# A change to a kernel

A Trainium2 kernel in raw Bass. Each change is traced through the code before it is run; then its result is given, and at the end why.

## The inputs

From the reference program:

~~~python
kernel_name = 'mk_decoder_preln_d1_seqx_r8_c416c8'
~~~

The reference program's inputs, by name, type and shape:

~~~text
x: float32 [64, 64, 128]
ctx_1024: float32 [64, 64, 128]
mask_BxSxS2_if1: int32 [64, 64, 64]
L0_attn_wq: float32 [128, 128]
L0_attn_bq: float32 [128]
L0_attn_wk: float32 [128, 128]
L0_attn_bk: float32 [128]
L0_attn_wv: float32 [128, 128]
L0_attn_bv: float32 [128]
L0_attn_wo: float32 [128, 128]
L0_attn_bo: float32 [128]
L0_xattn_qw: float32 [128, 128]
L0_xattn_qb: float32 [128]
L0_xattn_kw: float32 [128, 128]
L0_xattn_kb: float32 [128]
L0_xattn_vw: float32 [128, 128]
L0_xattn_vb: float32 [128]
L0_xattn_ow: float32 [128, 128]
L0_xattn_ob: float32 [128]
L0_ffn_centroids: float32 [8, 128]
L0_ffn_ln_g: float32 [8, 128]
L0_ffn_ln_b: float32 [8, 128]
L0_ffn_w1: float32 [8, 512, 128]
L0_ffn_b1: float32 [8, 512]
L0_ffn_w2: float32 [8, 128, 512]
L0_ffn_b2: float32 [8, 128]
~~~

## The kernel

This version passes the check below. Parts that the changes do not touch are left out, as marked.

~~~python
import concourse.bass as bass
from concourse import mybir
from contextlib import ExitStack
B, S, D, H = 64, 64, 128, 16
HD = D // H
E, F = 8, 512
P = 128
T = B * S
NT = T // P
CHUNK = 512
UNITS = CHUNK // P
SEQS = CHUNK // S
NCH = T // CHUNK
# ... lines 14 to 18 left out
FT = 40
FU = 10
RING = 5
# ... lines 22 to 27 stand in the diff
C_ID, C_TRI, C_COS, C_SIN = 0, 128, 256, 320
# ... lines 29 to 35 stand in the diff
                  w1t, w2t, b1c, b2, out):
    f32, f16, bf16, i32 = mybir.dt.float32, mybir.dt.float16, mybir.dt.bfloat16, mybir.dt.int32
    ALU, ACT, AX = mybir.AluOpType, mybir.ActivationFunctionType, mybir.AxisListType
    es = ExitStack()
    with es:
        def sb(name, shape, dt=f32):
# ... lines 42 to 49 stand in the diff
        negid = sb("negid", [P, P], bf16)
        idb = sb("idb", [P, P], bf16)
        dupid = [sb(f"dupid{b}", [P, 2, S], bf16) for b in range(2)]
        sel16 = sb("sel16", [P, 2, 2, GROUPS, STK], f16)
        ones = sb("ones", [P, P])
        minus_half = sb("minus_half", [P, UNITS])
        eps_col = sb("eps_col", [P, UNITS])
# ... lines 57 to 65 left out
        wpack = sb("wpack", [P, E, WCOLS])
# ... lines 67 to 83 left out
        spare_pool = sb("spare_pool", [P, FU])
# ... lines 85 to 95 left out
        on = sb("on", [P, H, HD])
# ... lines 97 to 99 left out
        def late_sb(i, *dims):
            size = 1
            for d in dims:
                size *= d
# ... lines 104 to 112 stand in the diff
        r2 = sb("r2", [P, UNITS])
# ... lines 114 to 138 stand in the diff
        hT = [late_sb(i, FC, P) for i in range(2)]
        yt = [late_sb(2, D + 1) for i in range(RING)]
        bank = [es.enter_context(nc.psum_tensor(f"bank{i}", [P, 512], f32)) for i in range(8)]
        bankA, bankB, bankO, bankY, bankP = bank[0:2], bank[2:4], bank[4], bank[5], bank[6:8]
        w_in, x_in, c_in = sem("w_in"), [sem("x_in0"), sem("x_in1")], [sem("c_in0"), sem("c_in1")]
        m_in, madd_ok = [sem("m_in0"), sem("m_in1")], sem("madd_ok")
        ffw_in, w1_in = sem("ffw_in"), sem("w1_in")
        sel_zero = sem("sel_zero")
        setup_dve, setup_pool = sem("setup_dve"), sem("setup_pool")
        v9_zero, v9_ok = sem("v9_zero"), sem("v9_ok")
        bo_mm, bo_done = sem("bo_mm"), sem("bo_done")
        spare, ln_own, ln_stats, rstd_own, rstd_ok = sem("spare"), sem("ln_own"), sem("ln_stats"), sem("rstd_own"), sem("rstd_ok")
        xn_ok, xb_ok = sem("xn_ok"), sem("xb_ok")
        p_mm, p_read = sem("p_mm"), [sem("p_read0"), sem("p_read1")]
        rope_ok, hi_ok, lo_ok = sem("rope_ok"), sem("hi_ok"), sem("lo_ok")
        kbd_ok = sem("kbd_ok")
        a_mm, mx_ok, b_mm, exp_ok, pv_mm = sem("a_mm"), sem("mx_ok"), sem("b_mm"), sem("exp_ok"), sem("pv_mm")
        rden_ok, on_ok, ot_mm, ot_ok, wo_mm, res_ok = (sem("rden_ok"), sem("on_ok"), sem("ot_mm"), sem("ot_ok"),
                                                       sem("wo_mm"), sem("res_ok"))
        b1_mm, b1_ok = sem("b1_mm"), sem("b1_ok")
# ... lines 159 to 174 stand in the diff
        START = 1
# ... lines 176 to 182 stand in the diff
        CROSS_ITEMS = [n for step in STEPS_CROSS for part in step for n in part]
        def items(k):
            return SELF_ITEMS if k % PH < 2 else CROSS_ITEMS
        def step_items(k, u, when):
            return (STEPS_SELF if k % PH < 2 else STEPS_CROSS)[u][when]
# ... lines 188 to 194 stand in the diff
        def place(k, item):
            return sum(len(items(j)) for j in range(k)) + items(k).index(item)
        def pbank(k, item):
            return place(k, item) % 2
        def written(it, k, item):
            return it * BODY_USES + (place(k, item) + 1)
        def earlier_read(it, k, item):
            return it * (BODY_USES // 2) + place(k, item) // 2
        def read_out(it, k, item):
            return it * (BODY_USES // 2) + (place(k, item) // 2 + 1)
        block = es.enter_context(nc.Block())
        @block.sync
        def _(sp):
# ... lines 208 to 233 left out
            for e in range(E):
                sp.dma_start(wpack[:, e, F:2 * F].rearrange("p (c d) -> p c d", c=FC),
                             w2t[e, :, :].rearrange("(c p) d -> p c d", p=P)).then_inc(ffw_in, 16)
                sp.dma_start(wpack[:, e, 2 * F + FC:WCOLS], b2[e:e + 1, :].to_broadcast([P, D])).then_inc(ffw_in, 16)
            with sp.Fori(0, ITERS - 1) as it:
                for k in range(2):
                    row = ((it + 1) * 2 + k) * CHUNK
                    sp.wait_ge(xn_ok, it * PH + (k + 3))
                    load_x(row, k)
                    sp.wait_ge(p_mm, written(it, k + 2, "C"))
                    load_ctx(row, k + 2)
                    sp.wait_ge(madd_ok, it * 2 + (k + 1))
# ... lines 246 to 256 stand in the diff
                sp.dma_start(wb[r][:, :], wflat[:, bass.ds(col, WCOLS)]).then_inc(wb_in[r], 16)
            def next_tiles(i, last):
                for j in range(FU):
                    sp.wait_ge(y_ok, i * FU + (j + 1 + Y0))
# ... lines 261 to 264 left out
            with sp.Fori(0, FT // FU - 1) as i:
                next_tiles(i, False)
            next_tiles(FT // FU - 1, True)
# ... lines 268 to 274 stand in the diff
                sp.dma_start(out[c * CHUNK:(c + 1) * CHUNK, :].rearrange("(u p) d -> p u d", p=P),
                             x2[:, 4 * c:4 * c + 4, :]).then_inc(out_done, 16)
            sp.wait_ge(out_done, 16 * (NT // 4))
# ... lines 278 to 286 stand in the diff
                        pe.wait_ge(p_mm, written(it, k, name) - 1)
                        pe.sem_inc(p_mm, 1)
                    return
                par, bk = k % 2, bankP[pbank(k, name)]
                if place(k, name) > 1 or k > 0:
                    pe.wait_ge(p_read[pbank(k, name)], earlier_read(it, k, name))
# ... lines 293 to 302 left out
                elif name[0] == "S":
                    part, g = "KQ".index(name[1]), int(name[2])
# ... lines 305 to 318 left out
                    last = nc.tensor.matmul(bk[:, :].rearrange("p (b s) -> p b s", b=SEQS), w[:, wi, :], (xnT if name[0] == "Q" else src)[:, :, 0, :], start=True, stop=True)
                last.then_inc(p_mm, 1)
            UB = PH * UNITS
            def bank_for(it, k, name):
                kk, nm = finish_place(it, k, name)
                pe.wait_ge(p_read[pbank(kk, nm)], earlier_read(it, kk, nm))
                return bankP[pbank(kk, nm)]
            def transpose_rows(it, k):
                bk = bank_for(it, k, "L")
                pe.wait_ge(xl_ok, finished(it, k))
                for u in range(UNITS):
                    last = nc.tensor.transpose(bk[:, u * P:(u + 1) * P], xl[:, u, :], ident)
                last.then_inc(p_mm, 1)
            def affinity(it, k):
                bk = bank_for(it, k, "A")
                kl, nl = finish_place(it, k, "L")
                pe.wait_ge(p_read[pbank(kl, nl)], read_out(it, kl, nl))
# ... lines 336 to 341 stand in the diff
                    pe.wait_ge(madd_ok, it * 2 + (k - 1))
                if u < 2:
                    pe.wait_ge(kbd_ok, it * (PH * 2) + (2 * k + u + 1))
                if u == 0:
                    for name in ("SQ2", "SQ3"):
                        pe.wait_ge(p_read[pbank(k, name)], read_out(it, k, name))
# ... lines 348 to 362 left out
            def scores_t(it, k, u, b):
                par = k % 2
# ... lines 365 to 426 left out
            def phase(it, k, last=False):
                for u in range(UNITS):
# ... lines 429 to 438 left out
                        item(it, k + 1, name)
                    if ahead or u < UNITS - 1:
# ... lines 441 to 449 stand in the diff
                        item(it, k + 1, name)
            phase(0, 0)
            with pe.Fori(0, ITERS - 1) as it:
                for k in range(1, PH + 1):
                    phase(it, k)
            for k in range(1, PH):
                phase(ITERS - 1, k, k == PH - 1)
            out_transpose(ITERS - 1, PH - 1, UNITS - 1)
# ... lines 458 to 467 stand in the diff
            def up_t(i, j):
                pe.wait_ge(xt_in[j % RING], i * (FU // RING * 16) + (j // RING + 1) * 16)
                pe.wait_ge(xtT_ok, i * FU + (j - 1 + XT0))
                nc.tensor.transpose(bankA[j % 2][:, 0:P], xt[j % RING][:, 0:D], ident).then_inc(xtT_mm, 1)
# ... lines 472 to 504 left out
        def _(act):
# ... lines 506 to 527 left out
            def values(it, k, name):
# ... lines 529 to 533 left out
                for t in range(2):
                    half = slice(t * S, (t + 1) * S)
                    ins = nc.scalar.activation(v9[k % 2][half, 4 * j:4 * j + 4, :, t, 0:HD], src[half, :, :, t, :], ACT.Copy)
                ins.then_inc(p_read[pbank(k, name)], 1)
            def stack(it, k, name):
                bk, g = bankP[pbank(k, name)], int(name[2])
# ... lines 540 to 542 left out
            def copy_rows_t(it, k):
                kk, nm = finish_place(it, k, "L")
# ... lines 545 to 551 left out
            def prepare(it, k, names):
                for name in names:
# ... lines 554 to 563 left out
                    elif name in ("V0", "V1"):
                        values(it, k, name)
            act.wait_ge(bo_mm, 1)
            nc.scalar.activation(bo_eff[:, :, :].rearrange("p a d -> p (a d)"), bankY[:, 0:2 * P], ACT.Copy).then_inc(bo_done, 1)
# ... lines 568 to 577 stand in the diff
                    ahead = not last
                    exps(it, k, u, 0)
                    if ahead and u == 2:
                        prepare(it, k + 1, ["K"])
# ... lines 582 to 593 left out
            with act.Fori(0, ITERS - 1) as it:
                for k in range(1, PH + 1):
                    phase(it, k)
            for k in range(1, PH):
# ... lines 598 to 604 stand in the diff
                if j > 0:
                    act.wait_ge(h_mm, i * FU + (j - 1 + START))
                nc.scalar.activation(xtT[j % 2][:, :], bankA[j % 2][:, 0:P], ACT.Copy).then_inc(xtT_ok, 1)
            def hidden_act(i, j):
                act.wait_ge(h_mm, i * FU + (j + 1 + START))
                act.wait_ge(y_mm, i * FU + (j - 1 + Y0))
                for c in range(2):
                    ins = nc.scalar.activation(hT[j % 2][:, c, :], bankB[j % 2][:, c * P:(c + 1) * P], ACT.Relu,
# ... lines 613 to 624 left out
        def _(dve):
            UB = PH * UNITS
            for s in (on_ok, res_ok):
                dve.sem_inc(s, START)
# ... lines 629 to 631 left out
            for i in range(2):
                for t in range(2):
                    ins = nc.vector.memset(v9[i][t * S:(t + 1) * S, :, :, t, HD], 1.0)
            ins.then_inc(v9_ok, 1)
# ... lines 636 to 641 stand in the diff
                for t in range(2):
                    nc.vector.tensor_copy(dupid[b][:, t, :], cst[:, C_ID + b * S:C_ID + (b + 1) * S]).then_inc(setup_dve, 1)
            dve.wait_ge(sel_zero, 1)
            for part, blocks in enumerate((((0, 2), (1,)), ((0, 1), (2,)))):
                for hl in range(2):
                    for blk in blocks[hl]:
                        ins = nc.vector.tensor_copy(sel16[:, part, hl, :, 32 * blk:32 * blk + 32],
                                                    ident.rearrange("p (g r) -> p g r", g=GROUPS))
            ins.then_inc(setup_dve, 1)
            def rows(k, u):
                return (xin if k % PH < 2 else x1)[k % 2][:, u, :]
            def row_stats(it, k, u):
# ... lines 654 to 658 left out
                ins = nc.vector.bn_stats(stats[:, u, :], rows(k, u))
                if u == UNITS - 1:
                    ins.then_inc(ln_own, 1)
            def moments(it, k):
                dve.wait_ge(ln_own, it * PH + (k + 1))
                nc.vector.memset(scratch[:, 0:1], 0.0).then_inc(spare, 1)
                for u in range(UNITS):
                    ins = nc.vector.bn_aggr(mv[:, u, :], stats[:, u, :])
                ins.then_inc(ln_stats, 1)
            def norm(it, k):
# ... lines 669 to 671 left out
                for u in range(UNITS):
                    ins = nc.vector.tensor_scalar(xn[:, u, :], rows(k, u), mv[:, u, 0:1], rstd[:, u:u + 1], ALU.subtract, ALU.mult)
# ... lines 674 to 721 left out
                nc.vector.tensor_copy((ks if name[1] == "K" else qs[k % 2])[:, g, :], bk[0:STK, :])\
# ... lines 723 to 744 left out
            def out_stats(it, k, u):
                dve.wait_ge(res_ok, it * UB + (k * UNITS + u + 1 + START))
                nc.vector.memset(scratch[:, 1:2], 0.0).then_inc(spare, 1)
                ins = nc.vector.bn_stats(stat3[:, u, :], x2[:, bass.ds(it * (2 * UNITS) + ((k % 2) * UNITS + u), 1), :]
# ... lines 749 to 751 left out
            def out_moments(it, k):
                dve.wait_ge(mv3_own, finished(it, k))
                nc.vector.memset(scratch[:, 2:3], 0.0).then_inc(spare, 1)
                for u in range(UNITS):
                    ins = nc.vector.bn_aggr(mv3[:, u, :], stat3[:, u, :])
                ins.then_inc(mv3_ok, 1)
            def third_norm(it, k):
                dve.wait_ge(b1_mm, 1)
                dve.wait_ge(scaled, 1)
                dve.wait_ge(xhat_ok, finished(it, k) - 1 + START)
                dve.wait_ge(base_ok, finished(it, k) - 1 + START)
                dve.wait_ge(r_ok, finished(it, k))
                for u in range(UNITS):
                    ins = nc.vector.tensor_scalar(xl[:, u, :], x2[:, bass.ds(it * (2 * UNITS) + ((k - 3) * UNITS + u), 1), :]
# ... lines 766 to 777 stand in the diff
                else:
                    out_stats(it, pk, pu)
            def phase(it, k, last=False, more=True):
                for u in range(UNITS):
                    ahead = not last
# ... lines 783 to 788 stand in the diff
                        rotate(it, k + 1, "Qr")
                    if ahead and u == UNITS - 1:
# ... lines 791 to 796 stand in the diff
                        moments(it, k + 1)
                    normalise(it, k, u)
                    if k > 2 and u == 0:
# ... lines 800 to 807 stand in the diff
                        if u == 1 and (k + 1) % PH < 2:
                            rotate(it, k + 1, "K")
                            rotate(it, k + 1, "Kr")
                        if u == 1 and (k + 1) % PH > 1:
                            mask_terms(it, k + 1)
                        if u == 2 and (k + 2) % PH < 2 and more:
                            for v in range(UNITS):
# ... lines 815 to 820 stand in the diff
            with dve.Fori(0, ITERS - 1) as it:
                for k in range(1, PH + 1):
                    phase(it, k)
            for k in range(1, PH):
                phase(ITERS - 1, k, k == PH - 1, False)
            copy_out_t(ITERS - 1, PH - 1, UNITS - 1)
            residual(ITERS - 1, PH - 1, UNITS - 1)
# ... lines 828 to 872 stand in the diff
            dve.wait_ge(sig_ok, 1)
            chained(nc.vector.tensor_scalar(amax[:, :], alpha[:, :], 1.0, None, ALU.add))
            chained(nc.vector.reciprocal(alpha[:, :], amax[:, :]))
            dve.sem_inc(relu_dve, Y0)
            dve.sem_inc(y_ok, Y0)
            def hidden(i, j):
                dve.wait_ge(h_mm, i * FU + (j + 1 + START))
                dve.wait_ge(y_mm, i * FU + (j - 1 + Y0))
                for c in range(2, FC):
                    ins = nc.vector.tensor_scalar(hT[j % 2][:, c, :], bankP[j % 2][:, (c - 2) * P:(c - 1) * P],
# ... lines 883 to 898 left out
            with dve.Fori(1, FT // FU - 1) as i:
                tiles(i, False, False)
            tiles(FT // FU - 1, False, True)
# ... lines 902 to 908 stand in the diff
            UB = PH * UNITS
            pool.sem_inc(base_ok, START)
            nc.gpsimd.memset(minus_half[:, :], -0.5)
            nc.gpsimd.memset(eps_col[:, :], EPS)
# ... lines 913 to 929 stand in the diff
                pool.wait_ge(ln_stats, it * PH + (k + 1))
                if k > 0:
                    pool.wait_ge(xn_ok, it * PH + k)
                nc.gpsimd.tensor_tensor(ve[:, :], mv[:, :, 1], eps_col[:, :], ALU.add).then_inc(rstd_own, 1)
# ... lines 934 to 960 left out
            def deviations(it, k):
                count = [(k - 3) * 5]
                def chained(ins):
                    count[0] += 1
                    ins.then_inc(r_own, 1)
                    pool.wait_ge(r_own, it * 10 + count[0])
                pool.wait_ge(mv3_ok, finished(it, k))
# ... lines 968 to 970 left out
                chained(nc.gpsimd.tensor_tensor(rtmp[:, :], rtmp[:, :], mv3[:, :, 1], ALU.mult))
                chained(nc.gpsimd.tensor_tensor(rtmp[:, :], rtmp[:, :], eps_col[:, :], ALU.add))
                pool.wait_ge(xhat_ok, finished(it, k) - 1 + START)
                nc.gpsimd.tensor_tensor(r2[:, :], rtmp[:, :], minus_half[:, :], ALU.pow).then_inc(r_ok, 1)
            def add_rows(it, k):
# ... lines 976 to 981 stand in the diff
                if k > 2:
                    deviations(it, k)
                if not last:
                    low(it, k + 1, 0)
# ... lines 986 to 994 stand in the diff
            for k in range(1, PH):
# ... lines 996 to 1007 stand in the diff
                    nc.gpsimd.tensor_tensor(spare_pool[:, j:j + 1], eps_col[:, 0:1], eps_col[:, 0:1], ALU.add).then_inc(yt_taken, 1)
                    pool.indirect_dma_start(ys_dram, bass.IndirectOffsetOnAxis(ap=yt[j % RING][:, D:D + 1].bitcast(i32), axis=0),
                                            yt[j % RING][:, 0:D], None).then_inc(yt_out[j % RING], 16)
def kernel(**inputs):
    import numpy as np
# ... lines 1013 to 1019 left out
    bq, bk = a["L0_attn_bq"], a["L0_attn_bk"]
    bias_cols = np.stack([bq, bq[rot], bk, bk[rot], a["L0_xattn_qb"], a["L0_xattn_kb"]], axis=1)
    consts = np.zeros((P, C_END), np.float32)
# ... lines 1023 to 1025 left out
    freqs = np.arange(S, dtype=np.float32)[:, None] * inv_freq[None, :]
    emb = np.concatenate([freqs, freqs], axis=-1)
    sign = np.where(np.arange(HD) < HD // 2, -1.0, 1.0)
    consts[:, C_COS:C_COS + S] = np.tile(np.cos(emb).T, (H, 1))
    consts[:, C_SIN:C_SIN + S] = np.tile((np.sin(emb) * sign).T, (H, 1))
# ... lines 1031 to 1042 stand in the diff
        "bo_rows": np.stack([a["L0_attn_bo"], a["L0_xattn_ob"]])[None],
        "consts": consts, "centro": a["L0_ffn_centroids"].T, "ln_g": a["L0_ffn_ln_g"].T, "ln_b": a["L0_ffn_ln_b"].T,
        "w1t": a["L0_ffn_w1"].transpose(0, 2, 1), "w2t": a["L0_ffn_w2"].transpose(0, 2, 1),
        "b1c": a["L0_ffn_b1"].reshape(E, FC, P).transpose(2, 0, 1), "b2": a["L0_ffn_b2"],
# ... lines 1047 to 1056 left out
~~~

## The check

Each version is built for the chip and then run in the instruction-level simulator with its race detector on. The run must end, and the outputs must be finite and agree with the reference within bounds. A version can fail by a data race, a semaphore race, a deadlock, NaN or inf, wrong values, a read of memory that it has not written, or a refusal by the build. The simulator fills memory that was never written with NaN and refuses most reads of bytes that still belong to an earlier tile. The race detector takes semaphore waits and drains, with what follows from them, as order. Queue order serves between TensorE's matmuls and transposes, except in the row-tile case below; on another engine it does not order a compute instruction's write after an earlier compute instruction's read, whatever the distance. It also counts as data races, when nothing orders them, two engines on one PSUM bank and 32-partition quadrant, reads included; two matmuls from different row tiles of one tiling mode into one bank and quadrant; and two Pool instructions in which different Q7 cores both read or both write the same 16 partitions, the cores being counted from each operand's start partition. A wait on an engine's compute instruction covers its earlier compute instructions. Most reads of SBUF or PSUM bytes last written under another tensor's name are refused, padding included.

## Change 1, to the kernel above

~~~diff
--- before.py
+++ after.py
@@ -22,6 +22,9 @@
 EPS = 1e-5
 MASKED = -2.0 ** 40
 SCALE = HD ** -0.5
+CAP = T + P
+SPARE = FT - NT
+PADS = (E + SPARE) * P
 WCOLS = F + F + FC + D
 PH = 4
 ITERS = NCH // 2
@@ -29,7 +32,8 @@
 C_MASK = 384
 C_RANK = 388
 C_SEG = 396
-C_IOTA = C_SEG + E * NT
+C_REGION = C_SEG + E * UNITS
+C_IOTA = C_REGION + E
 C_END = C_IOTA + FT
 (WQ, WQR, WK, WKR, WV, WO, XQ, XK, XV, XO) = range(10)
 def decoder_layer(nc, x, tok_ids, pad_ids, ctx_in, mask_q, mask_k, wts, bias_cols, bv_cols, bo_rows, consts, centro, ln_g, ln_b,
@@ -42,8 +46,8 @@
             return es.enter_context(nc.sbuf_tensor(name, shape, dt))
         def sem(name):
             return es.enter_context(nc.semaphore(name))
-        xs_dram = nc.dram_tensor("sorted_in", (FT * P, D + 1), f32, kind="Internal").ap()
-        ys_dram = nc.dram_tensor("results", (T + FT * P, D), f32, kind="Internal").ap()
+        xs_dram = nc.dram_tensor("sorted_in", (E * CAP + SPARE * P, D + 1), f32, kind="Internal").ap()
+        ys_dram = nc.dram_tensor("results", (T + PADS, D), f32, kind="Internal").ap()
         cst = sb("cst", [P, C_END])
         ident = cst[:, C_ID:C_ID + P]
         tri = cst[:, C_TRI:C_TRI + P]
@@ -104,9 +108,10 @@
             got, late[i] = late[i][:, 0:size], late[i][:, size:]
             return got if len(dims) == 1 else got.rearrange("p (a b) -> p a b", a=dims[0])
         x2 = sb("x2", [P, NT, D])
-        pads = sb("pads", [P, FT])
+        pads = sb("pads", [P, E + SPARE])
         toks = sb("toks", [P, NT])
-        xhat = sb("xhat", [P, NT, D + 1])
+        xhat = [sb(f"xhat{i}", [P, UNITS, D + 1]) for i in range(2)]
+        ybuf = wpack[:, :, :].rearrange("p e c -> p (e c)")[:, 0:NT * D].rearrange("p (t d) -> p t d", d=D)
         stat3 = sb("stat3", [P, UNITS, 6])
         mv3 = sb("mv3", [P, UNITS, 2])
         r1 = sb("r1", [P, UNITS])
@@ -114,25 +119,34 @@
         rtmp = sb("rtmp", [P, UNITS])
         xl = late_sb(2, UNITS, D)
         xlT = late_sb(2, UNITS, P)
-        aff = late_sb(2, NT, E)
-        amax = late_sb(0, NT)
-        alpha = late_sb(0, NT)
-        eq = late_sb(1, NT, E)
-        sel = late_sb(0, NT)
-        oh = late_sb(1, E, NT)
-        pre = late_sb(1, E, NT)
-        tot = late_sb(1, E, NT)
-        inc = late_sb(1, E, NT)
+        aff = sb("aff", [P, UNITS, E])
+        amaxc = sb("amaxc", [P, UNITS])
+        eq = sb("eq", [P, UNITS, E])
+        eqr = sb("eqr", [P, UNITS, E])
+        sel = sb("sel", [P, UNITS])
+        oh = sb("oh", [P, E, UNITS])
+        inc = sb("inc", [P, E, UNITS])
+        row = [sb(f"row{i}", [P, E, UNITS]) for i in range(4)]
+        carry = sb("carry", [P, E])
+        posf = sb("posf", [P, UNITS])
+        pos = [sb(f"pos{i}", [P, UNITS], i32) for i in range(2)]
+        amax = sb("amax", [P, NT])
+        alpha = sb("alpha", [P, NT])
+        count = sb("count", [P, E])
         gt = late_sb(0, NT)
         gt2 = late_sb(1, E, NT)
         ntile = sb("ntile", [P, E])
         tinc = sb("tinc", [P, E])
-        texc = sb("texc", [P, E])
-        posf = late_sb(0, NT)
-        pos = sb("pos", [P, NT], i32)
+        delta = sb("delta", [P, E])
         geq = late_sb(1, FT, E)
+        gdel = late_sb(1, FT, E)
         etf = late_sb(0, FT)
+        etm = late_sb(0, FT)
+        trf = late_sb(0, FT)
         et = sb("et", [P, FT], i32)
+        trow = sb("trow", [P, FT], i32)
+        padrow = sb("padrow", [P, E], i32)
+        padsrc = late_sb(0, E, D + 1)
         wb = [kbd_mem[i // 3][:, (i % 3) * 2 * WCOLS:(i % 3 + 1) * 2 * WCOLS].bitcast(f32) for i in range(4)] + [late_sb(2, WCOLS)]
         xt = [late_sb(0, D + 1) for i in range(RING)]
         xtT = [late_sb(1, P) for i in range(2)]
@@ -159,16 +173,17 @@
         mv3_own, mv3_ok, r_own, r_ok = sem("mv3_own"), sem("mv3_ok"), sem("r_own"), sem("r_ok")
         xl_ok = sem("xl_ok")
         xhat_ok, base_ok = sem("xhat_ok"), sem("base_ok")
-        route, amax_ok, sig_ok, oh_ok, rank_mm, rank_ok, et_ok = (sem("route"), sem("amax_ok"), sem("sig_ok"), sem("oh_ok"),
+        table, route, amax_ok, sig_ok, oh_ok, rank_mm, rank_ok, et_ok = (sem("table"), sem("route"), sem("amax_ok"), sem("sig_ok"), sem("oh_ok"),
                                                                   sem("rank_mm"), sem("rank_ok"), sem("et_ok"))
-        zeroed, scattered, scaled = sem("zeroed"), sem("scattered"), sem("scaled")
+        scattered, scaled = [sem("scattered0"), sem("scattered1")], sem("scaled")
+        route2, pads_ok, pad_out, tok_ok, pos_seen = sem("route2"), sem("pads_ok"), sem("pad_out"), sem("tok_ok"), sem("pos_seen")
         wb_in = [sem(f"wb_in{r}") for r in range(RING)]
         xt_in = [sem(f"xt_in{r}") for r in range(RING)]
         yt_out = [sem(f"yt_out{r}") for r in range(RING)]
         xtT_mm, xtT_ok, h_mm, relu_act, relu_dve, y_mm, y_ok = (sem("xtT_mm"), sem("xtT_ok"), sem("h_mm"), sem("relu_act"),
                                                                 sem("relu_dve"), sem("y_mm"), sem("y_ok"))
         yg_in = [sem(f"yg_in{c}") for c in range(NT // 4)]
-        pad_in, tok_in, yt_taken = sem("pad_in"), sem("tok_in"), sem("yt_taken")
+        pad_in, yt_taken = sem("pad_in"), sem("yt_taken")
         out_ok, out_done = sem("out_ok"), sem("out_done")
         B1_COL = H * (HD + 1)
         wflat = wpack[:, :, :].rearrange("p e c -> p (e c)")
@@ -176,7 +191,7 @@
         EXP0, PV0 = 2, 4
         XT0, RELU0, Y0 = 2, 2, 4
         STEPS_SELF = [[[], [], []], [[], ["T"], ["K", "Kr"]], [["Q", "Qr"], [], ["SK0", "SK1", "SK2", "SK3"]],
-                      [["SQ0", "SQ1", "SQ2", "SQ3", "L"], [], ["A", "V0"]], [["V1"]]]
+                      [["SQ0", "SQ1", "SQ2", "SQ3", "L"], ["A"], ["V0", "R"]], [["V1"]]]
         STEPS_CROSS = [[[], [], []], [[], ["C", "T"], ["K"]], [["Q"], [], ["SK0", "SK1", "SK2", "SK3"]],
                        [["SQ0", "SQ1", "SQ2", "SQ3"], [], ["V0"]], [["V1"]]]
         SELF_ITEMS = [n for step in STEPS_SELF for part in step for n in part]
@@ -188,7 +203,7 @@
         BODY_USES = 2 * len(SELF_ITEMS) + 2 * len(CROSS_ITEMS)
         def finish_place(it, k, name):
             if isinstance(it, int) and it == ITERS - 1:
-                return PH, {"L": "T", "A": "K"}[name] if k < PH else {"L": "Kr", "A": "Q"}[name]
+                return PH, {"L": "T", "A": "K", "R": "Kr"}[name] if k < PH else {"L": "Q", "A": "Qr", "R": "SK0"}[name]
             return k + 1, name
         def finished(it, k):
             return it * 2 + (k - 2)
@@ -246,11 +261,18 @@
                     load_masks(row, k + 2)
             sp.wait_ge(ffw_in, 16 * (1 + 2 * E))
             sp.wait_ge(scaled, 1)
-            sp.wait_ge(scattered, 16 * NT)
+            sp.wait_ge(pads_ok, 1)
+            sp.wait_ge(tok_ok, 1)
+            for e in range(E):
+                first = sp.value_load(padrow[0:1, e:e + 1], min_val=e * CAP, max_val=e * CAP + T)
+                sp.dma_start(xs_dram[bass.ds(first, P), :], padsrc[:, e, :]).then_inc(pad_out, 16)
+            for par in range(2):
+                sp.wait_ge(scattered[par], 16 + ITERS * 16 * UNITS)
+            sp.wait_ge(pad_out, 16 * E)
             sp.wait_ge(et_ok, 1)
             sp.wait_ge(b1_ok, 1)
             def load_tile(tile, r):
-                row = sp.snap(tile * P)
+                row = sp.value_load(trow[0:1, bass.ds(tile, 1)], min_val=0, max_val=E * CAP + (SPARE - 1) * P)
                 expert = sp.value_load(et[0:1, bass.ds(tile, 1)], min_val=0, max_val=E - 1)
                 col = sp.snap(expert * WCOLS)
                 sp.dma_start(xt[r][:, :], xs_dram[bass.ds(row, P), :]).then_inc(xt_in[r], 16)
@@ -268,7 +290,7 @@
             for r in range(RING):
                 sp.wait_ge(yt_out[r], FT // RING * 16)
             for c in range(NT // 4):
-                sp.dma_start(xhat[:, 4 * c:4 * c + 4, 0:D],
+                sp.dma_start(ybuf[:, 4 * c:4 * c + 4, :],
                              ys_dram[c * CHUNK:(c + 1) * CHUNK, :].rearrange("(u p) d -> p u d", p=P)).then_inc(yg_in[c], 16)
             for c in range(NT // 4):
                 sp.wait_ge(out_ok, 4 * c + 4)
@@ -278,9 +300,9 @@
         @block.tensor
         def _(pe):
             def item(it, k, name):
-                if name in "LA":
+                if name in "LAR":
                     if k > PH - 1:
-                        (transpose_rows if name == "L" else affinity)(it, k - 1)
+                        {"L": transpose_rows, "A": affinity, "R": ranks}[name](it, k - 1)
                     else:
                         pe.wait_ge(p_read[pbank(k, name)], earlier_read(it, k, name))
                         pe.sem_inc(p_read[pbank(k, name)], 1)
@@ -336,6 +358,12 @@
                 for u in range(UNITS):
                     last = nc.tensor.matmul(bk[:, u * E:(u + 1) * E], xlT[:, u, :], cT[:, :], start=True, stop=True)
                 last.then_inc(p_mm, 1)
+            def ranks(it, k):
+                bk = bank_for(it, k, "R")
+                pe.wait_ge(oh_ok, finished(it, k))
+                ohf = oh[:, :, :].rearrange("p e t -> p (e t)")
+                nc.tensor.matmul(bk[:, 0:E * UNITS], tri, ohf, start=True, stop=True)
+                nc.tensor.matmul(bk[:, E * UNITS:2 * E * UNITS], ones[:, :], ohf, start=True, stop=True).then_inc(p_mm, 1)
             def scores(it, k, u):
                 par = k % 2
                 if u == 0 and k % PH > 1:
@@ -441,9 +469,11 @@
                         scores(it, k + (u + 1) // UNITS, (u + 1) % UNITS)
                     for name in step_items(k + 1, u, 1) if ahead else ():
                         item(it, k + 1, name)
+                    if last and u == 3:
+                        affinity(it, k)
                     attend(it, k, u)
                     if last and u == 3:
-                        affinity(it, k)
+                        ranks(it, k)
                     if u == 0:
                         item(it, k, "V1")
                     for name in step_items(k + 1, u, 2) if ahead else ():
@@ -458,10 +488,7 @@
             out_project(ITERS - 1, PH - 1, UNITS - 1)
             transpose_rows(ITERS - 1, PH)
             affinity(ITERS - 1, PH)
-            pe.wait_ge(oh_ok, 1)
-            nc.tensor.matmul(bankP[0][:, 0:E * NT], tri, oh[:, :, :].rearrange("p e t -> p (e t)"), start=True, stop=True)
-            nc.tensor.matmul(bankP[1][:, 0:E * NT], ones[:, :], oh[:, :, :].rearrange("p e t -> p (e t)"),
-                             start=True, stop=True).then_inc(rank_mm, 1)
+            ranks(ITERS - 1, PH)
             pe.wait_ge(on_ok, NT * 2 + START)
             hidden_bias(E // 2, E)
             pe.wait_ge(b1_ok, 1)
@@ -568,10 +595,9 @@
             act.wait_ge(v9_ok, 1)
             prepare(0, 0, items(0)[:-1])
             def expert_rows(it, k):
+                act.wait_ge(scattered[k - 3], it * (16 * UNITS) + 16)
                 for u in range(UNITS):
-                    ins = nc.scalar.activation(
-                        xhat[:, bass.ds(it * (2 * UNITS) + ((k - 3) * UNITS + u), 1), 0:D].rearrange("p a d -> p (a d)"),
-                        xl[:, u, :], ACT.Copy, scale=r2[:, u:u + 1])
+                    ins = nc.scalar.activation(xhat[k - 3][:, u, 0:D], xl[:, u, :], ACT.Copy, scale=r2[:, u:u + 1])
                 ins.then_inc(xhat_ok, 1)
             def phase(it, k, last=False):
                 for u in range(UNITS):
@@ -598,7 +624,7 @@
                 phase(ITERS - 1, k, k == PH - 1)
             copy_rows_t(ITERS - 1, PH)
             expert_rows(ITERS - 1, PH)
-            act.wait_ge(amax_ok, 1)
+            act.wait_ge(amax_ok, NCH)
             nc.scalar.activation(alpha[:, :], amax[:, :], ACT.Exp, scale=-1.0).then_inc(sig_ok, 1)
             def copy_tile_t(i, j):
                 act.wait_ge(xtT_mm, i * FU + (j + 1))
@@ -636,6 +662,7 @@
             nc.vector.memset(sel16[:, :, :, :, :], 0.0).then_inc(sel_zero, 1)
             nc.vector.memset(ones[:, :], 1.0).then_inc(setup_dve, 1)
             dve.wait_ge(w_in, 80)
+            nc.vector.tensor_copy(carry[:, :], cst[:, C_REGION:C_REGION + E])
             nc.vector.tensor_scalar(negid[:, :], ident, -1.0, None, ALU.mult).then_inc(setup_dve, 1)
             nc.vector.tensor_copy(idb[:, :], ident).then_inc(setup_dve, 1)
             for b in range(2):
@@ -766,12 +793,50 @@
                                                   .rearrange("p a d -> p (a d)"), mv3[:, u, 0:1], r1[:, u:u + 1],
                                                   ALU.subtract, ALU.mult)
                 ins.then_inc(xl_ok, 1)
-            def copy_affinity(it, k):
+            STEPS_A, STEPS_R = 4, 7
+            def first_expert(it, k):
+                n = [0]
+                def chained(ins):
+                    n[0] += 1
+                    ins.then_inc(route, 1)
+                    dve.wait_ge(route, it * (2 * STEPS_A) + ((k - 3) * STEPS_A + n[0]))
                 kk, nm = finish_place(it, k, "A")
                 dve.wait_ge(p_mm, written(it, kk, nm))
-                nc.vector.tensor_copy(aff[:, bass.ds(it * (2 * UNITS) + (k - 3) * UNITS, UNITS), :],
-                                      bankP[pbank(kk, nm)][:, 0:UNITS * E].rearrange("p (u e) -> p u e", e=E))\
+                nc.vector.tensor_copy(aff[:, :, :], bankP[pbank(kk, nm)][:, 0:UNITS * E].rearrange("p (u e) -> p u e", e=E))\
                     .then_inc(p_read[pbank(kk, nm)], 1)
+                dve.wait_ge(p_read[pbank(kk, nm)], read_out(it, kk, nm))
+                chained(nc.vector.tensor_reduce(amaxc[:, :], aff[:, :, :], AX.X, ALU.max))
+                chained(nc.vector.tensor_tensor(eq[:, :, :], aff[:, :, :], amaxc[:, :].unsqueeze(2).broadcast_to([P, UNITS, E]), ALU.is_ge))
+                chained(nc.vector.tensor_tensor(eqr[:, :, :], eq[:, :, :],
+                                                cst[:, C_RANK:C_RANK + E].unsqueeze(1).broadcast_to([P, UNITS, E]), ALU.mult))
+                chained(nc.vector.tensor_reduce(sel[:, :], eqr[:, :, :], AX.X, ALU.max))
+                nc.vector.tensor_tensor(oh[:, :, :], sel[:, :].unsqueeze(1).broadcast_to([P, E, UNITS]),
+                                        cst[:, C_RANK:C_RANK + E].unsqueeze(2).broadcast_to([P, E, UNITS]), ALU.is_equal).then_inc(oh_ok, 1)
+                nc.vector.tensor_copy(amax[:, bass.ds(it * (2 * UNITS) + (k - 3) * UNITS, UNITS)], amaxc[:, :]).then_inc(amax_ok, 1)
+            def positions(it, k):
+                n = [0]
+                def chained(ins):
+                    n[0] += 1
+                    ins.then_inc(route2, 1)
+                    dve.wait_ge(route2, it * (2 * STEPS_R) + ((k - 3) * STEPS_R + n[0]))
+                kk, nm = finish_place(it, k, "R")
+                bk = bankP[pbank(kk, nm)]
+                flat = [r[:, :, :].rearrange("p e t -> p (e t)") for r in row]
+                pre, tot = bk[:, 0:E * UNITS], bk[:, E * UNITS:2 * E * UNITS]
+                dve.wait_ge(p_mm, written(it, kk, nm))
+                chained(nc.vector.tensor_tensor_scan(inc[:, :, :].rearrange("p e t -> p (e t)"), cst[:, C_SEG:C_SEG + E * UNITS],
+                                                     tot, 0.0, ALU.mult, ALU.add))
+                chained(nc.vector.tensor_tensor(flat[0], inc[:, :, :].rearrange("p e t -> p (e t)"), tot, ALU.subtract))
+                nc.vector.tensor_tensor(flat[1], flat[0], pre, ALU.add).then_inc(p_read[pbank(kk, nm)], 1)
+                dve.wait_ge(p_read[pbank(kk, nm)], read_out(it, kk, nm))
+                chained(nc.vector.tensor_tensor(row[2][:, :, :], row[1][:, :, :], carry[:, :].unsqueeze(2).broadcast_to([P, E, UNITS]), ALU.add))
+                chained(nc.vector.tensor_tensor(carry[:, :], carry[:, :], inc[:, :, UNITS - 1], ALU.add))
+                chained(nc.vector.tensor_tensor(row[3][:, :, :], row[2][:, :, :], oh[:, :, :], ALU.mult))
+                chained(nc.vector.tensor_reduce(posf[:, :], row[3][:, :, :].rearrange("p e t -> p t e"), AX.X, ALU.add))
+                dve.wait_ge(scattered[k - 3], it * (16 * UNITS) + 16)
+                chained(nc.vector.tensor_copy(xhat[k - 3][:, :, D:D + 1].rearrange("p t d -> p (t d)").bitcast(i32),
+                                              toks[:, bass.ds(it * (2 * UNITS) + (k - 3) * UNITS, UNITS)].bitcast(i32)))
+                nc.vector.tensor_copy(pos[k - 3][:, :], posf[:, :]).then_inc(rank_ok, 1)
             def stats_unit(it, pk, pu):
                 if pk % PH < 2:
                     row_stats(it, pk + 2, pu)
@@ -783,6 +848,9 @@
                     pk, pu = (k, u - 1) if u else (k - 1, UNITS - 1)
                     if k or u:
                         copy_out_t(it, pk, pu)
+                        if (k, u) == (2, 1):
+                            for half in range(2):
+                                dve.wait_ge(scattered[half], 16)
                         residual(it, pk, pu)
                     if ahead and u == 2 and (k + 1) % PH < 2:
                         rotate(it, k + 1, "Q")
@@ -791,6 +859,8 @@
                         mask_keys(it, k + 1, False)
                     if ahead or u < UNITS - 1:
                         maxima(it, k + (u + 1) // UNITS, (u + 1) % UNITS)
+                    if k > 2 and u == 3:
+                        first_expert(it, k)
                     if k or u:
                         stats_unit(it, pk, pu)
                     if ahead and u == 0:
@@ -800,8 +870,6 @@
                         out_moments(it, k)
                     if k > 2 and u == 2:
                         third_norm(it, k)
-                    if k > 2 and u == 3:
-                        copy_affinity(it, k)
                     if ahead:
                         if u == 0:
                             norm(it, k + 1)
@@ -815,6 +883,8 @@
                                 row_stats(it, k + 2, v)
                         if u == UNITS - 1:
                             mask_keys(it, k + 1, True)
+                    if k > 2 and u == 3:
+                        positions(it, k)
             for u in range(UNITS):
                 row_stats(0, 1, u)
             phase(0, 0)
@@ -828,45 +898,30 @@
             stats_unit(ITERS - 1, PH - 1, UNITS - 1)
             out_moments(ITERS - 1, PH)
             third_norm(ITERS - 1, PH)
-            copy_affinity(ITERS - 1, PH)
+            first_expert(ITERS - 1, PH)
+            positions(ITERS - 1, PH)
             step = [0]
             def chained(ins):
                 step[0] += 1
-                ins.then_inc(route, 1)
-                dve.wait_ge(route, step[0])
-            kk, nm = finish_place(ITERS - 1, PH, "A")
-            dve.wait_ge(p_read[pbank(kk, nm)], read_out(ITERS - 1, kk, nm))
-            nc.vector.tensor_reduce(amax[:, :], aff[:, :, :], AX.X, ALU.max).then_inc(amax_ok, 1)
-            dve.wait_ge(amax_ok, 1)
-            chained(nc.vector.tensor_tensor(eq[:, :, :], aff[:, :, :], amax[:, :].unsqueeze(2).broadcast_to([P, NT, E]), ALU.is_ge))
-            chained(nc.vector.tensor_tensor(eq[:, :, :], eq[:, :, :], cst[:, C_RANK:C_RANK + E].unsqueeze(1).broadcast_to([P, NT, E]),
-                                            ALU.mult))
-            chained(nc.vector.tensor_reduce(sel[:, :], eq[:, :, :], AX.X, ALU.max))
-            nc.vector.tensor_tensor(oh[:, :, :], sel[:, :].unsqueeze(1).broadcast_to([P, E, NT]),
-                                    cst[:, C_RANK:C_RANK + E].unsqueeze(2).broadcast_to([P, E, NT]), ALU.is_equal).then_inc(oh_ok, 1)
-            dve.wait_ge(rank_mm, 1)
-            nc.vector.tensor_copy(pre[:, :, :].rearrange("p e t -> p (e t)"), bankP[0][:, 0:E * NT])
-            chained(nc.vector.tensor_copy(tot[:, :, :].rearrange("p e t -> p (e t)"), bankP[1][:, 0:E * NT]))
-            chained(nc.vector.tensor_tensor_scan(inc[:, :, :].rearrange("p e t -> p (e t)"), cst[:, C_SEG:C_SEG + E * NT],
-                                                 tot[:, :, :].rearrange("p e t -> p (e t)"), 0.0, ALU.mult, ALU.add))
+                ins.then_inc(table, 1)
+                dve.wait_ge(table, step[0])
+            nc.vector.tensor_copy(padrow[:, :], carry[:, :]).then_inc(pads_ok, 1)
+            chained(nc.vector.tensor_tensor(count[:, :], carry[:, :], cst[:, C_REGION:C_REGION + E], ALU.subtract))
             chained(nc.vector.tensor_scalar(gt[:, :], cst[:, C_IOTA:C_IOTA + NT], float(P), None, ALU.mult))
-            chained(nc.vector.tensor_tensor(gt2[:, :, :], inc[:, :, NT - 1].unsqueeze(2).broadcast_to([P, E, NT]),
+            chained(nc.vector.tensor_tensor(gt2[:, :, :], count[:, :].unsqueeze(2).broadcast_to([P, E, NT]),
                                             gt[:, :].unsqueeze(1).broadcast_to([P, E, NT]), ALU.is_gt))
             chained(nc.vector.tensor_reduce(ntile[:, :], gt2[:, :, :], AX.X, ALU.add))
             chained(nc.vector.tensor_tensor_scan(tinc[:, :], ones[:, 0:E], ntile[:, :], 0.0, ALU.mult, ALU.add))
-            chained(nc.vector.tensor_tensor(texc[:, :], tinc[:, :], ntile[:, :], ALU.subtract))
-            chained(nc.vector.tensor_tensor(inc[:, :, :], inc[:, :, :], tot[:, :, :], ALU.subtract))
-            chained(nc.vector.tensor_tensor(inc[:, :, :], inc[:, :, :], pre[:, :, :], ALU.add))
-            chained(nc.vector.scalar_tensor_tensor(inc[:, :, :], texc[:, :].unsqueeze(2).broadcast_to([P, E, NT]), float(P),
-                                                   inc[:, :, :], ALU.mult, ALU.add))
-            chained(nc.vector.tensor_tensor(inc[:, :, :], inc[:, :, :], oh[:, :, :], ALU.mult))
-            chained(nc.vector.tensor_reduce(posf[:, :], inc[:, :, :].rearrange("p e t -> p t e"), AX.X, ALU.add))
-            nc.vector.tensor_copy(pos[:, :], posf[:, :]).then_inc(rank_ok, 1)
             chained(nc.vector.tensor_tensor(geq[:, :, :], cst[:, C_IOTA:C_IOTA + FT].unsqueeze(2).broadcast_to([P, FT, E]),
                                             tinc[:, :].unsqueeze(1).broadcast_to([P, FT, E]), ALU.is_ge))
             chained(nc.vector.tensor_reduce(etf[:, :], geq[:, :, :], AX.X, ALU.add))
-            chained(nc.vector.tensor_scalar(etf[:, :], etf[:, :], float(E - 1), None, ALU.min))
-            nc.vector.tensor_copy(et[:, :], etf[:, :]).then_inc(et_ok, 1)
+            chained(nc.vector.tensor_scalar(etm[:, :], etf[:, :], float(E - 1), None, ALU.min))
+            nc.vector.tensor_copy(et[:, :], etm[:, :])
+            chained(nc.vector.tensor_scalar(delta[:, :], ntile[:, :], -float(P), float(CAP), ALU.mult, ALU.add))
+            chained(nc.vector.tensor_tensor(gdel[:, :, :], geq[:, :, :], delta[:, :].unsqueeze(1).broadcast_to([P, FT, E]), ALU.mult))
+            chained(nc.vector.tensor_reduce(trf[:, :], gdel[:, :, :], AX.X, ALU.add))
+            chained(nc.vector.scalar_tensor_tensor(trf[:, :], cst[:, C_IOTA:C_IOTA + FT], float(P), trf[:, :], ALU.mult, ALU.add))
+            nc.vector.tensor_copy(trow[:, :], trf[:, :]).then_inc(et_ok, 1)
             dve.wait_ge(b1_mm, 2)
             nc.vector.tensor_tensor(wpack[:, :, 2 * F:2 * F + FC], bankO[:, B1_COL:B1_COL + E * FC].rearrange("p (e c) -> p e c", e=E),
                                     b1raw[:, :, :], ALU.add).then_inc(b1_ok, 1)
@@ -902,7 +957,7 @@
             dve.wait_ge(base_ok, NCH + START)
             for t in range(NT):
                 dve.wait_ge(yg_in[t // 4], 16)
-                nc.vector.scalar_tensor_tensor(x2[:, t, :], xhat[:, t, 0:D], alpha[:, t:t + 1], x2[:, t, :],
+                nc.vector.scalar_tensor_tensor(x2[:, t, :], ybuf[:, t, :], alpha[:, t:t + 1], x2[:, t, :],
                                                ALU.mult, ALU.add).then_inc(out_ok, 1)
         @block.gpsimd
         def _(pool):
@@ -913,17 +968,15 @@
             more = x2[:, :, :].rearrange("p t d -> p (t d)")[:, 0:(FT - NT) * (D + 1)].rearrange("p (t d) -> p t d", d=D + 1)
             pool.dma_start(pads[:, :].bitcast(i32), pad_ids).then_inc(pad_in, 16)
             pool.dma_start(toks[:, :].bitcast(i32), tok_ids).then_inc(pad_in, 16)
-            nc.gpsimd.memset(xhat[:, :, 0:D], 0.0)
             nc.gpsimd.memset(more[:, :, 0:D], 0.0)
             pool.wait_ge(pad_in, 32)
-            for rows_of, first, count in ((xhat, 0, NT), (more, NT, FT - NT)):
-                last = nc.gpsimd.tensor_copy(rows_of[:, 0:count, D:D + 1].rearrange("p t d -> p (t d)").bitcast(i32),
-                                             pads[:, first:first + count].bitcast(i32))
-            last.then_inc(setup_pool, 1)
+            nc.gpsimd.tensor_copy(more[:, :, D:D + 1].rearrange("p t d -> p (t d)").bitcast(i32), pads[:, E:E + SPARE].bitcast(i32))\
+                .then_inc(setup_pool, 1)
             pool.wait_ge(setup_pool, 1)
-            for rows_of, first, count in ((xhat, 0, NT), (more, NT, FT - NT)):
-                pool.dma_start(xs_dram[first * P:(first + count) * P, :].rearrange("(u p) d -> p u d", p=P),
-                               rows_of[:, 0:count, :]).then_inc(zeroed, 16)
+            for half in range(2):
+                part = slice(half * SPARE // 2, (half + 1) * SPARE // 2)
+                pool.dma_start(xs_dram[E * CAP + part.start * P:E * CAP + part.stop * P, :].rearrange("(u p) d -> p u d", p=P),
+                               more[:, part, :]).then_inc(scattered[half], 16)
             def rows(k):
                 return (xin if k % PH < 2 else x1)[k % 2]
             def prepare_rows(it, k):
@@ -976,6 +1029,15 @@
                 pool.wait_ge(xl_ok, finished(it, k))
                 part = x2[:, bass.ds(it * (2 * UNITS) + (k - 3) * UNITS, UNITS), :]
                 nc.gpsimd.tensor_tensor(part, part, xl[:, :, :], ALU.add).then_inc(base_ok, 1)
+            def scatter(it, k):
+                pool.wait_ge(xhat_ok, finished(it, k) + START)
+                nc.gpsimd.tensor_tensor(spare_pool[:, 0:1], eps_col[:, 0:1], eps_col[:, 0:1], ALU.add).then_inc(pos_seen, 1)
+                pool.wait_ge(rank_ok, finished(it, k))
+                nc.gpsimd.tensor_tensor(spare_pool[:, 1:2], eps_col[:, 0:1], eps_col[:, 0:1], ALU.add).then_inc(pos_seen, 1)
+                for u in range(UNITS):
+                    pool.indirect_dma_start(xs_dram, bass.IndirectOffsetOnAxis(ap=pos[k - 3][:, u:u + 1], axis=0),
+                                            xhat[k - 3][:, u, :], None).then_inc(scattered[k - 3], 16)
+                pool.wait_ge(pos_seen, finished(it, k) * 2)
             def phase(it, k, last=False):
                 if not last:
                     prepare_rows(it, k + 1)
@@ -986,9 +1048,8 @@
                     low(it, k + 1, 1)
                 if k > 2:
                     add_rows(it, k)
+                    scatter(it, k)
             phase(0, 0)
-            pool.wait_ge(zeroed, 32)
-            nc.gpsimd.tensor_copy(xhat[:, :, D:D + 1].rearrange("p t d -> p (t d)").bitcast(i32), toks[:, :].bitcast(i32)).then_inc(tok_in, 1)
             with pool.Fori(0, ITERS - 1) as it:
                 for k in range(1, PH + 1):
                     phase(it, k)
@@ -996,12 +1057,10 @@
                 phase(ITERS - 1, k, k == PH - 1)
             deviations(ITERS - 1, PH)
             add_rows(ITERS - 1, PH)
-            pool.wait_ge(xhat_ok, NCH + START)
-            pool.wait_ge(tok_in, 1)
-            pool.wait_ge(rank_ok, 1)
-            for t in range(NT):
-                pool.indirect_dma_start(xs_dram, bass.IndirectOffsetOnAxis(ap=pos[:, t:t + 1], axis=0), xhat[:, t, :], None)\
-                    .then_inc(scattered, 16)
+            scatter(ITERS - 1, PH)
+            nc.gpsimd.memset(padsrc[:, :, 0:D], 0.0)
+            nc.gpsimd.tensor_copy(padsrc[:, :, D:D + 1].rearrange("p t d -> p (t d)").bitcast(i32), pads[:, 0:E].bitcast(i32))\
+                .then_inc(tok_ok, 1)
             with pool.Fori(0, FT // FU) as i:
                 for j in range(FU):
                     pool.wait_ge(y_ok, i * FU + (j + 1 + Y0))
@@ -1031,12 +1090,13 @@
     for s in range(GH):
         consts[:, C_MASK + s] = (np.arange(P) % 32) // HD == s
     consts[:, C_RANK:C_RANK + E] = E - np.arange(E)
-    consts[:, C_SEG:C_SEG + E * NT] = np.arange(E * NT) % NT != 0
+    consts[:, C_SEG:C_SEG + E * UNITS] = np.arange(E * UNITS) % UNITS != 0
+    consts[:, C_REGION:C_REGION + E] = CAP * np.arange(E)
     consts[:, C_IOTA:C_IOTA + FT] = np.arange(FT)
     arrays = {
         "x": a["x"].reshape(T, D),
         "tok_ids": np.arange(T, dtype=np.int32).reshape(NT, P).T,
-        "pad_ids": T + np.arange(FT * P, dtype=np.int32).reshape(FT, P).T,
+        "pad_ids": T + np.arange(PADS, dtype=np.int32).reshape(-1, P).T,
         "ctx": a["ctx_1024"].reshape(T, D),
         "mask_q": a["mask_BxSxS2_if1"].reshape(T, S), "mask_k": a["mask_BxSxS2_if1"].transpose(0, 2, 1).reshape(T, S), "wts": wts, "bias_cols": bias_cols,
         "bv_cols": np.stack([a["L0_attn_bv"], a["L0_xattn_vb"]], axis=1),
~~~

### Trace

1. Hunks in order.
- Constants: CAP=4096+128=4224, SPARE=40-32=8, PADS=16*128=2048; C_REGION=396+32=428, C_IOTA=436, C_END=476.
- DRAM: `sorted_in` gets eight 4224-row regions plus 1024 rows; `results` gets 4096+2048.
- SBUF: `xhat` becomes two chunk buffers, `ybuf` a view of `wpack`; routing buffers leave `late_sb`; `gdel`, `etm`, `trf`, `padsrc` enter it.
- Semaphores: `scattered` split; `table`, `route2`, `pads_ok`, `pad_out`, `tok_ok`, `pos_seen` added.
- `STEPS_SELF`: "A" moves before `attend`, "R" is added; `finish_place` remapped.
- Sync: pad rows stored, `trow` read. PE: `ranks`. ACT: new waits. DVE: `first_expert`, `positions`, new table. Pool: per-chunk `scatter`.

2. Item arithmetic. The self list is T,K,Kr,Q,Qr,SK0-3,SQ0-3,L,A,V0,R,V1 = 18; cross is 14. BODY_USES=64, still even, so each bank has 32 uses per trip. In phase 3, k+1=4: L is place 77 (bank 1), A 78 (bank 0), V0 79, R 80 (bank 0), V1 81. The issue order on PE (L, A, `attend`, V0, R, then V1 at the next u=0) equals the list order, so `written` matches. `name in "LAR"` matches no other item name. Counts agree.

3. Last trip. T,K,Kr are places 64,65,66; Q,Qr,SK0 are 67,68,69. Order issued: L, A, R for k=3, then L, A, R for PH: consecutive. R(k=3) on bank 0 waits earlier_read 33 beyond the base, which is T's read, given by the copy of L. A(PH) on bank 0 waits 34, which is R's `flat[1]` increment. No use is skipped.

4. Does A before `attend` stop the machine? A needs L copied by ACT and, on bank 0, SQ3's read. `scores(k+1,0)`, issued just before, already waits SQ2 and SQ3. The place of `copy_rows_t` in ACT's phase, and whether it precedes an exp that needs `attend(k,3)`, is in left-out lines; nothing printed makes a cycle. On DVE `maxima(k+1,0)` precedes `first_expert`, matching scores then A on PE. `positions` follows `normalise(k,3)`, while R follows `attend(k,3)`. That direction agrees.

5. Does Pool's `scatter` block work needed earlier? It waits `rank_ok`, given at the end of DVE phase k. Pool has already done `prepare_rows(k+1)`, `deviations(k)`, both `low(k+1,·)` and `add_rows(k)` by then, which include what phase k's tail needs. Phase k+1 work on DVE starts after `positions`. The order closes.

6. Chain counts. `first_expert` chains max, is_ge, mult, max = 4 = STEPS_A. `positions` chains scan, subtract, carry-add, carry update, mult, reduce, id copy = 7 = STEPS_R. For it=0: k=3 waits 1..4 and 1..7, k=4 waits 5..8 and 8..14; it=1 starts at 9 and 15. Exact.

7. PSUM operands in `positions`. The scan takes `cst` and `tot`, each tensor_tensor takes at most one PSUM input: legal by the Trainium skill's PSUM page (one PSUM tensor input for VectorE). The second matmul has start=True in the same bank; that page says bits, not data, are cleared, so `pre` in columns 0-31 stays. Both matmuls precede the p_mm increment, and the reads end with `flat[1]`'s increment.

8. Reuse of `oh`, `aff`, `amaxc`, `posf`. PE's read of `oh` is finished when DVE passes p_mm for R, before the next write. The unchained reads of `amaxc` and `posf` are covered by later waits on DVE's own `route2` and `route`. `carry` is read by row[2] and waited before the update. Its first value comes after `w_in` 80, beside `negid` from the same table.

9. `scattered`. The setup DMA gives 16 to each half, then each trip adds 4*16 per parity. ACT and DVE wait it*64+16 before touching `xhat[k-3]` or `pos[k-3]`: 16 at it=0, 80 at it=1, 208 at it=3. Sync waits 16+4*64=272, the full sum. The next batch is issued only after these waits led to `xhat_ok` and `rank_ok`, so no partial count can satisfy them. That fits the DMA page's warning about shared semaphores, since each of these waits asks for the full sum issued by then.

10. Who writes before the first read? `toks` on DVE: the setup DMA behind `scattered` was issued after `pool.wait_ge(pad_in, 32)`, so the chain reaches it. `more` lies in x2's first 1032 floats; the first x2 write is the residual of (2,0), reached at (k,u)=(2,1), where DVE waits both halves at 16. xhat columns 0-127 come from ACT, column 128 from DVE; `scatter` waits both before the DMA.

11. Position values. row[1] is earlier tiles of the chunk plus the rank within the tile; `carry` adds e*4224 plus earlier chunks. C_SEG is zero at multiples of 4, matching UNITS. At the end `padrow`=e*4224+count, at most e*4224+4096, and 128 more rows just fit. Pads fill count+128 rows, which covers a tile end at most 127 past count, so no unwritten row is loaded.

12. `trow`: for tile i of expert e, i*128 plus the sum over earlier experts of (4224-128*ntile) is e*4224+(i-texc)*128. Past the total it is 33792+(i-total)*128; total is at least 32, so the last is at most 33792+896, the declared maximum. Ids for pads reach 4096+2047, inside `results`.

13. Pad stores against scatters still in flight: the stores are issued after `pads_ok` and `tok_ok`, before `scattered` is awaited. Rows are disjoint, because scattered positions lie below `carry`. The detector's treatment of indirect rows is not printed; the old scatters also overlapped one another in flight.

14. `padsrc` in `late[0]`: Pool writes it after `rank_ok`=8 and `xhat_ok`=9, behind the last attention work. `late[0]` grows by 984 floats while `late[1]` and `late[2]` shrink; its capacity is in left-out lines. `ybuf` needs 4096 of 9248 floats, loaded after all `yt_out`, so weight reads are over.

15. Alpha: `amax_ok` rises once per chunk, 8=NCH, so `amax` is whole before the exp. The tail's bankP writes follow `et_ok`, hence `positions`.

16. The printed lines close every data path. The riskiest new access is the reuse of `xhat` and `pos` under the scatter DMAs, closed by `dve.wait_ge(scattered[k - 3], it * (16 * UNITS) + 16)` and its ACT twin. What remains open is ACT's hidden order against the earlier A, and the room in `late[0]`. The forecast is a pass.

Verdict before the run: it passes the check (chance of passing: 70 in 100).

### Result

The version passed the check.

## Why change 1 passed

A near version failed with a data race:

~~~text
RaceCondition: Single-core race (core 0)
WRITE(x2) without proper synchronization with prior op READ(x2) that updates scattered0 to 16, but this WRITE only waited on scattered0 >= 0. The prior op is SDMA packets on SWDGE queue 0 (qPoolDynamic) engines 0,1,2,3,4,5,6,7,8,9,10,11,12,13,14,15 (#2 on engine 0).
Prior Instruction I-7639 :  PL DMACopy wait:S[setup_pool]>=1 out=[dt.float32@sorted_in_set+4359168:[[129, 128], [16512, 4], [1, 129]]] in=[dt.float32@x2_set:[[4096, 128], [129, 4], [1, 129]]] queue=qPoolDynamic mode=Copy oob_is_err=True cce_op=AluOpType.bypass single_packet=False ant_dge_precooked=False  update:S[scattered0]+=16
[cut]
~~~

From that version to this one:

~~~diff
--- before.py
+++ after.py
@@ -849,4 +849,7 @@
                     if k or u:
                         copy_out_t(it, pk, pu)
+                        if (k, u) == (2, 1):
+                            for half in range(2):
+                                dve.wait_ge(scattered[half], 16)
                         residual(it, pk, pu)
                     if ahead and u == 2 and (k + 1) % PH < 2:
~~~

The easiest place to break is the zero source of the spare tiles. `more` is a view of the first 8*129 = 1032 floats per partition of `x2`, and two Pool DMAs read it while `residual` later overwrites the same bytes. The first such write is `residual(it, 2, 0)`, issued at `(k, u) == (2, 1)`. There `dve.wait_ge(scattered[half], 16)` for both halves comes first. Each half reads four tiles, 516 floats, so chunk 0's 512 floats lie inside half 0, and chunk 1 touches both halves.

The near version differs only by these three lines. Its message names I-7639, the half-0 DMA (33792*129 = 4359168), as the reader of `x2`, and a WRITE(x2) that had waited for `scattered0 >= 0`. The writer is likely the `residual` of chunk 0; the printed part does not name it.

In the kernel before the change, `pool.wait_ge(zeroed, 32)` stood after Pool's `phase(0, 0)`. Later DVE work waits on Pool, likely through left-out lines, so the DMAs' reads of `x2` were ordered before it. The change removes that wait.

The rule is from the DMA page: only the full count of 16 means that the transfer has finished. The message applies it to a write after a read.

On a chip. No chip run of this version is shown, and a pass in the simulator leaves that open.

The trace in hindsight. The forecast was right. Step 10 decided it: it placed `more` in the first 1032 floats of `x2` and named the wait for both halves at (2,1). Step 16 then called the reuse of `xhat` and `pos` the riskiest access, while the near version broke on `x2`. Step 4's order of ACT, step 14's room in `late[0]` and step 15's link from `et_ok` to the `bankP` writes rested on left-out lines. The pass settles these for the simulator, and with them step 13's doubt over pad stores beside scatters in flight.

To carry over. When a change removes a wait on setup DMAs whose source borrows a buffer used later, find the first later writer of the borrowed bytes and check that it is ordered after the full completion of every DMA that reads them, for instance by a wait for the full completion count on its own engine or on one whose later work it waits for.
